# First version of a fused pre-norm GNN layer in raw Bass: node transform, edge gather and windowed segment sum, out-of-window fallback, output projection

A Trainium2 kernel in raw Bass, reviewed for correctness before it was run.

## The reference

~~~python
import numpy as np
import jax
import jax.numpy as jnp
def _softmax(x, axis=-1):
    return jax.nn.softmax(x, axis=axis)
def _gelu(x):
    return jax.nn.gelu(x, approximate=True)
def _silu(x):
    return jax.nn.silu(x)
def _sigmoid(x):
    return jax.nn.sigmoid(x)
def _layernorm(x, axis=-1, eps=1e-05):
    m = jnp.mean(x, axis=axis, keepdims=True)
    v = jnp.var(x, axis=axis, keepdims=True)
    return (x - m) / jnp.sqrt(v + eps)
def _scatter_add(tgt, idx, src, axis=0):
    return tgt.at[idx].add(src)
def _segment_sum(src, seg, n):
    return jax.ops.segment_sum(src, seg, n)
kernel_name = 'mk_gnn_preln_d1_gnn_r8_a29f98'
def setup_inputs(seed: int=0):
    np.random.seed(seed)
    _w = jnp.asarray
    def _rec_inputs():
        import jax
        import jax.numpy as jnp
        _gk = jax.random.key(seed)
        x = -8.776e-05 + 1 * jax.random.normal(jax.random.fold_in(_gk, 1), (6250, 256), jnp.float32)
        _s = jax.random.randint(jax.random.fold_in(_gk, 2), (100000,), 0, 6250, jnp.int32)
        _d = jax.random.randint(jax.random.fold_in(_gk, 3), (100000,), 0, 6250, jnp.int32)
        _loop = jnp.arange(6250, dtype=jnp.int32)
        src = jnp.concatenate([_s, _d, _loop])
        dst = jnp.concatenate([_d, _s, _loop])
        _o = jnp.argsort(dst, stable=True)
        src = src[_o]
        dst = dst[_o]
        edge_attr_128 = -0.000128692 + 0.999872 * jax.random.normal(jax.random.fold_in(_gk, 11), (206250, 128), jnp.float32)
        return (x, src, dst, edge_attr_128)
    x, src, dst, edge_attr_128 = _rec_inputs()
    def _L0_gnn_setup():
        import jax, jax.numpy as jnp
        import numpy as np
        N_NODES = 2500
        N_EDGES = 40000
        NODE_DIM = 256
        EDGE_DIM = 128
        key = jax.random.key(seed)
        ks = jax.random.split(key, 10)
        s_n = 1.0 / np.sqrt(NODE_DIM)
        s_e = 1.0 / np.sqrt(EDGE_DIM)
        return {'node_features': jax.random.normal(ks[0], (N_NODES, NODE_DIM), jnp.float32), 'edge_features': jax.random.normal(ks[1], (N_EDGES, EDGE_DIM), jnp.float32), 'edge_indices': jax.random.randint(ks[2], (N_EDGES, 2), 0, N_NODES, jnp.int64), 'W_node': jax.random.uniform(ks[3], (NODE_DIM, NODE_DIM), jnp.float32, -s_n, s_n), 'b_node': jax.random.uniform(ks[4], (NODE_DIM,), jnp.float32, -s_n, s_n), 'W_edge': jax.random.uniform(ks[5], (EDGE_DIM, NODE_DIM), jnp.float32, -s_e, s_e), 'b_edge': jax.random.uniform(ks[6], (NODE_DIM,), jnp.float32, -s_e, s_e), 'W_out': jax.random.uniform(ks[7], (NODE_DIM, NODE_DIM), jnp.float32, -s_n, s_n), 'b_out': jax.random.uniform(ks[8], (NODE_DIM,), jnp.float32, -s_n, s_n)}
    _L0_gnn_all = _L0_gnn_setup()
    _L0_gnn_in = {k: v for k, v in _L0_gnn_all.items() if k in ('W_node', 'b_node', 'W_edge', 'b_edge', 'W_out', 'b_out')}
    del _L0_gnn_all
    return {'x': x, 'src': src, 'dst': dst, 'edge_attr_128': edge_attr_128, 'L0_gnn_W_node': _L0_gnn_in['W_node'], 'L0_gnn_b_node': _L0_gnn_in['b_node'], 'L0_gnn_W_edge': _L0_gnn_in['W_edge'], 'L0_gnn_b_edge': _L0_gnn_in['b_edge'], 'L0_gnn_W_out': _L0_gnn_in['W_out'], 'L0_gnn_b_out': _L0_gnn_in['b_out']}
def reference(x, src, dst, edge_attr_128, L0_gnn_W_node, L0_gnn_b_node, L0_gnn_W_edge, L0_gnn_b_edge, L0_gnn_W_out, L0_gnn_b_out):
    import jax
    import jax.numpy as jnp
    def _L0_gnn_ref(node_features, edge_features, edge_indices, W_node, b_node, W_edge, b_edge, W_out, b_out):
        import jax, jax.numpy as jnp
        import numpy as np
        N_NODES = 2500
        N_EDGES = 40000
        NODE_DIM = 256
        EDGE_DIM = 128
        node_t = node_features @ W_node + b_node
        edge_t = edge_features @ W_edge + b_edge
        src = edge_indices[:, 0]
        dst = edge_indices[:, 1]
        messages = node_t[src] * edge_t
        aggregated = jax.ops.segment_sum(messages, dst, num_segments=node_features.shape[0])
        return aggregated @ W_out + b_out
    edge_index_t = jnp.stack([src, dst], axis=1)
    h = jnp.maximum(_layernorm(x, axis=-1), 0.0)
    x = x + _L0_gnn_ref(h, edge_attr_128, edge_index_t, L0_gnn_W_node, L0_gnn_b_node, L0_gnn_W_edge, L0_gnn_b_edge, L0_gnn_W_out, L0_gnn_b_out)
    return x
_drawn_inputs = setup_inputs
def setup_inputs(seed=0):
    import zlib
    import numpy as np
    out = dict(_drawn_inputs(seed))
    spreads = {}
    factors = {}
    for name, (base, spread) in spreads.items():
        noise = np.random.default_rng([zlib.crc32(name.encode()), seed]).standard_normal(out[name].shape)
        drawn = base * np.exp(spread * noise) if base else spread * noise
        out[name] = jnp.asarray(drawn.astype(out[name].dtype))
    for name, factor in factors.items():
        out[name] = (out[name] * factor).astype(out[name].dtype)
    return out
~~~

## The kernel

A first version; none has passed the check yet.

The kernel normalises the nodes, stores `h @ W_node + b_node` to a DRAM table, then walks the dst-sorted edges in 202 groups of 1024. For each group it gathers source rows, multiplies them by the projected edge features, and sums them into a 64-node window with a one-hot matmul that is added into `aggT`. A maximum over all edges that fall outside their window becomes `far_flag`, and a slow path runs only when that flag is positive. The output projection and the residual follow, with every engine ordered by hand-written semaphores and the bias added through a three-part bf16 split.

~~~python
import numpy as np
def gnn_program(nc, x, src, dst, edge_attr, w_node, b_node, w_edge, b_edge, w_out, b_out, out):
    import concourse.bass as bass
    from concourse import mybir
    from contextlib import ExitStack
    F32, BF16, I32 = mybir.dt.float32, mybir.dt.bfloat16, mybir.dt.int32
    ALU = mybir.AluOpType
    ACT = mybir.ActivationFunctionType
    AX = mybir.AxisListType
    P = 128
    N, D = x.shape
    E, K = edge_attr.shape
    H = D // P
    EPS = 1e-5
    TPG = 8
    GE = TPG * P
    G = -(-E // GE)
    GF = E // GE
    GTAIL = E - GF * GE
    WIN = 64
    NT = -(-N // P)
    NTAIL = N - (NT - 1) * P
    NQ = -(-NT // 4)
    NPAIR = NT // 2
    BW = 512
    NB = -(-N // BW)
    AW = NB * BW
    assert G % 2 == 0 and NT % 8 == 1 and AW >= N + WIN and GTAIL > 0
    ctx = ExitStack()
    with ctx:
        def sb(name, shape, dt=F32):
            return ctx.enter_context(nc.sbuf_tensor(name, shape, dt))
        def ps(name, shape, dt=F32):
            return ctx.enter_context(nc.psum_tensor(name, shape, dt))
        def sem(name):
            return ctx.enter_context(nc.semaphore(name))
        node_table = nc.dram_tensor("node_table", (N, D), F32, kind="Internal").ap()
        x_sb = sb("x_sb", [P, NQ * 4 * D])
        aggT = sb("aggT", [P, H, AW])
        gathered = sb("gathered", [P, 2, TPG, D])
        h_sb = gathered[:, :, 0:4, :]
        e_sb = sb("e_sb", [P, 2, TPG * K])
        eT_sb = sb("eT_sb", [P, 2, 4, P])
        msg = sb("msg", [P, 4, 2, D])
        sel = sb("sel", [P, 2, TPG, WIN])
        src_all = sb("src_all", [P, G + 2, TPG], I32)
        src_stage = sb("src_stage", [P, 2, TPG], I32)
        dst_all = sb("dst_all", [P, G, TPG], I32)
        dst_f = sb("dst_f", [P, G, TPG])
        rel = sb("rel", [P, G, TPG])
        far = dst_all[:, :, :].bitcast(F32)
        base_f = sb("base_f", [P, G])
        base_i = sb("base_i", [1, G], I32)
        wn_sb = sb("wn_sb", [P, H, D])
        we_sb = sb("we_sb", [P, D])
        wo_sb = sb("wo_sb", [P, H, D])
        ident = sb("ident", [P, P])
        iota_w = sb("iota_w", [P, BW])
        ones = sb("ones", [P, P])
        ones3 = sb("ones3", [3, P], BF16)
        b_row = sb("b_row", [1, 3, D])
        b_part = sb("b_part", [1, 3, 3, D], BF16)
        b_rest = sb("b_rest", [1, 2, 3, D])
        bias3 = sb("bias3", [3, 3, D], BF16)
        eps_col = sb("eps_col", [P, 1])
        stat = sb("stat", [P, 2, 4, 6])
        mv = sb("mv", [P, 2, 4, 2])
        std = sb("std", [P, 2, 4])
        rstd = sb("rstd", [P, 2, 4])
        nmr = sb("nmr", [P, 2, 4])
        farmax = sb("farmax", [P, 1])
        farmax1 = sb("farmax1", [1, 1])
        far_flag = sb("far_flag", [1, 1], I32)
        s_idx = sb("s_idx", [P, 3], I32)
        s_f = sb("s_f", [P, 8])
        ps_T = [ps(f"ps_T{i}", [P, 4, P]) for i in range(2)]
        ps_E = [ps(f"ps_E{i}", [P, 2, D]) for i in range(2)]
        ps_A = [ps(f"ps_A{i}", [P, H, 256]) for i in range(2)]
        ps_B = [ps(f"ps_B{i}", [P, BW]) for i in range(2)]
        consts_set = sem("consts_set")
        ident_zero = sem("ident_zero")
        weights_loaded = sem("weights_loaded")
        bias_loaded = sem("bias_loaded")
        bias_split = sem("bias_split")
        bias3_loaded = sem("bias3_loaded")
        idx_set = sem("idx_set")
        src_loaded = sem("src_loaded")
        dst_loaded = sem("dst_loaded")
        prep = sem("prep")
        base_ready = sem("base_ready")
        farT_ready = sem("farT_ready")
        farmax_ready = sem("farmax_ready")
        flag_ready = sem("flag_ready")
        x_loaded = [sem(f"x_loaded{z}") for z in range(2)]
        stats_done = sem("stats_done")
        moments_done = sem("moments_done")
        std_done = sem("std_done")
        rstd_done = sem("rstd_done")
        scale_ready = sem("scale_ready")
        h_ready = sem("h_ready")
        h_turned = sem("h_turned")
        hT_ready = sem("hT_ready")
        node_mm = sem("node_mm")
        node_copied = sem("node_copied")
        node_stored = [sem(f"node_stored{z}") for z in range(2)]
        e_loaded = [sem(f"e_loaded{z}") for z in range(2)]
        idx_staged = sem("idx_staged")
        gather_turn = sem("gather_turn")
        rows_landed = [[sem(f"rows_landed{s}{h}") for h in range(2)] for s in range(2)]
        e_turned = sem("e_turned")
        eT_ready = sem("eT_ready")
        edge_mm = sem("edge_mm")
        msg_ready = sem("msg_ready")
        sel_ready = sem("sel_ready")
        seg_done = sem("seg_done")
        flushed = sem("flushed")
        g_go = sem("g_go")
        g_loaded = sem("g_loaded")
        g_turn = sem("g_turn")
        g_rows = sem("g_rows")
        g_eT = sem("g_eT")
        g_eTc = sem("g_eTc")
        g_mm = sem("g_mm")
        g_chain = sem("g_chain")
        g_sel = sem("g_sel")
        g_sum = sem("g_sum")
        g_add = sem("g_add")
        agg_final = sem("agg_final")
        aT_ready = sem("aT_ready")
        out_mm = sem("out_mm")
        out_ready = sem("out_ready")
        out_stored = [sem(f"out_stored{z}") for z in range(2)]
        FIRST = 0
        node_pairs_total = NPAIR + 1
        def xt(t, n=1):
            return x_sb[:, bass.ds(t * D, n * D)]
        def rows_of(ap, first, tiles):
            return ap[bass.ds(first * P, tiles * P), :].rearrange("(t p) d -> p t d", p=P)
        block = ctx.enter_context(nc.Block())
        @block.sync
        def _(sp):
            sp.dma_start(b_row[0:1, 0, :], b_node.rearrange("(a d) -> a d", a=1)).then_inc(bias_loaded, 16)
            sp.dma_start(b_row[0:1, 1, :], b_edge.rearrange("(a d) -> a d", a=1)).then_inc(bias_loaded, 16)
            sp.dma_start(b_row[0:1, 2, :], b_out.rearrange("(a d) -> a d", a=1)).then_inc(bias_loaded, 16)
            sp.dma_start(wn_sb[:], w_node.rearrange("(h p) d -> p h d", p=P)).then_inc(weights_loaded, 16)
            sp.wait_ge(bias_split, 5)
            for k in range(3):
                sp.dma_start(bias3[k:k + 1, :, :], b_part[0:1, k, :, :]).then_inc(bias3_loaded, 16)
            sp.dma_start(we_sb[:], w_edge).then_inc(weights_loaded, 16)
            sp.dma_start(wo_sb[:], w_out.rearrange("(h p) d -> p h d", p=P)).then_inc(weights_loaded, 16)
            sp.wait_ge(idx_set, 2)
            tp, tr = GTAIL // TPG, GTAIL % TPG
            for arr, tile, landed in ((src, src_all, src_loaded), (dst, dst_all, dst_loaded)):
                sp.dma_start(tile[:, 0:GF, :], arr[0:GF * GE].rearrange("(g p j) -> p g j", p=P, j=TPG)
                             ).then_inc(landed, 16)
                sp.dma_start(tile[0:tp, GF, :], arr[GF * GE:GF * GE + tp * TPG].rearrange("(p j) -> p j", j=TPG)
                             ).then_inc(landed, 16)
                sp.dma_start(tile[tp:tp + 1, GF, 0:tr], arr[E - tr:E].rearrange("(p j) -> p j", p=1)
                             ).then_inc(landed, 16)
            for s in range(2):
                sp.dma_start(e_sb[:, s, :], edge_attr[s * GE:(s + 1) * GE, :].rearrange("(p j) k -> p (j k)", j=TPG)
                             ).then_inc(e_loaded[s], 16)
            def store_pair(i, u):
                v = 4 * i + u
                sp.wait_ge(node_copied, v + 1)
                sp.dma_start(rows_of(node_table, 2 * v, 2), msg[:, u % 2, :, :]).then_inc(node_stored[u % 2], 16)
            for u in range(4):
                store_pair(0, u)
            with sp.Fori(1, NPAIR // 4) as i:
                for u in range(4):
                    store_pair(i, u)
            sp.wait_ge(node_copied, NPAIR + 1)
            sp.dma_start(node_table[N - NTAIL:N, :], msg[0:NTAIL, 0, 0, :]).then_inc(node_stored[0], 16)
            def load_edges(i, s):
                g = 2 * i + s
                sp.wait_ge(e_turned, 2 * g - 2)
                sp.dma_start(e_sb[:, s, :], edge_attr[bass.ds(g * GE, GE), :].rearrange("(p j) k -> p (j k)", j=TPG)
                             ).then_inc(e_loaded[s], 16)
            with sp.Fori(1, G // 2 - 1) as i:
                load_edges(i, 0)
                load_edges(i, 1)
            load_edges(G // 2 - 1, 0)
            sp.wait_ge(e_turned, 2 * (G - 1) - 2)
            sp.dma_start(e_sb[0:tp, 1, :], edge_attr[GF * GE:GF * GE + tp * TPG, :].rearrange("(p j) k -> p (j k)", j=TPG)
                         ).then_inc(e_loaded[1], 16)
            sp.dma_start(e_sb[tp:tp + 1, 1, 0:tr * K], edge_attr[E - tr:E, :].rearrange("(p j) k -> p (j k)", p=1)
                         ).then_inc(e_loaded[1], 16)
            sp.wait_ge(flag_ready, 1)
            flag = sp.value_load(far_flag[0:1, 0:1], min_val=0, max_val=N)
            with sp.If(flag > 0):
                def load_tile(g, j, n):
                    tau = g * TPG + j
                    e0 = g * GE + j * P
                    sp.wait_ge(g_go, tau + 1)
                    sp.dma_start(e_sb[0:n, 0, 0:K], edge_attr[bass.ds(e0, n), :]).then_inc(g_loaded, 16)
                    sp.dma_start(s_idx[0:n, 0:1], src[bass.ds(e0, n)].rearrange("(p a) -> p a", a=1)).then_inc(g_loaded, 16)
                    sp.dma_start(s_idx[0:n, 1:2], dst[bass.ds(e0, n)].rearrange("(p a) -> p a", a=1)).then_inc(g_loaded, 16)
                    sp.dma_start(s_idx[:, 2:3], dst[bass.ds(g * GE, 1)].rearrange("(p a) -> p a", a=1)
                                 .to_broadcast([P, 1])).then_inc(g_loaded, 16)
                with sp.Fori(0, GF) as g:
                    with sp.Fori(0, TPG) as j:
                        load_tile(g, j, P)
                for j in range(-(-GTAIL // P)):
                    load_tile(GF, j, min(P, GTAIL - j * P))
            def store_out(i, u):
                v = 4 * i + u
                sp.wait_ge(out_ready, v + 1)
                sp.dma_start(rows_of(out, 2 * v, 2), msg[:, u % 2, :, :]).then_inc(out_stored[u % 2], 16)
            for u in range(4):
                store_out(0, u)
            with sp.Fori(1, NPAIR // 4) as i:
                for u in range(4):
                    store_out(i, u)
            sp.wait_ge(out_ready, NPAIR + 1)
            sp.dma_start(out[N - NTAIL:N, :], msg[0:NTAIL, 0, 0, :]).then_inc(out_stored[0], 16)
            sp.wait_ge(out_stored[0], 16 * (NPAIR // 2 + 1))
            sp.wait_ge(out_stored[1], 16 * (NPAIR // 2))
        @block.gpsimd
        def _(pool):
            def load_x(i, z):
                w = 2 * i + z
                pool.dma_start(xt(4 * w, 4).rearrange("p (t d) -> p t d", d=D), rows_of(x, 4 * w, 4)
                               ).then_inc(x_loaded[z], 16)
            load_x(0, 0)
            load_x(0, 1)
            pool.memset(ident[:], 0.0).then_inc(ident_zero, 1)
            pool.memset(ones[:], 1.0).then_inc(consts_set, 1)
            pool.memset(ones3[:], 1.0).then_inc(consts_set, 1)
            pool.memset(eps_col[:], EPS).then_inc(consts_set, 1)
            pool.wait_ge(ident_zero, 1)
            pool.affine_select(out=ident[:], in_=ident[:], compare_op=ALU.not_equal, fill=1.0, base=0,
                               pattern=[[-1, P]], channel_multiplier=1).then_inc(consts_set, 1)
            pool.memset(src_all[:], 0).then_inc(idx_set, 1)
            pool.memset(dst_all[:], -1).then_inc(idx_set, 1)
            pool.memset(x_sb[:, (NT - 1) * D:], 0.0).then_inc(consts_set, 1)
            pool.iota(iota_w[:], pattern=[[1, BW]], base=0, channel_multiplier=0,
                      allow_small_or_imprecise_dtypes=True).then_inc(consts_set, 1)
            with pool.Fori(1, NQ // 2) as i:
                for z in range(2):
                    pool.wait_ge(x_loaded[z], 16 * i)
                    pool.sem_inc(gather_turn, 1)
                    load_x(i, z)
            pool.wait_ge(consts_set, 6)
            pool.wait_ge(x_loaded[0], 16 * (NQ // 2))
            pool.dma_start(x_sb[0:NTAIL, (NT - 1) * D:NT * D], x[N - NTAIL:N, :]).then_inc(x_loaded[0], 16)
            pool.memset(aggT[:], 0.0).then_inc(consts_set, 1)
            pool.wait_ge(node_stored[0], 16 * (NPAIR // 2 + 1))
            pool.wait_ge(node_stored[1], 16 * (NPAIR // 2))
            def gather(i, s):
                pool.wait_ge(idx_staged, 2 * i + s + 1)
                pool.sem_inc(gather_turn, 1)
                for j in range(TPG):
                    pool.indirect_dma_start(out=gathered[:, s, j, :], out_offset=None, in_=node_table,
                                            in_offset=bass.IndirectOffsetOnAxis(ap=src_stage[:, s, j:j + 1], axis=0)
                                            ).then_inc(rows_landed[s][j // 4], 16)
            gather(0, 0)
            gather(0, 1)
            with pool.Fori(1, G // 2) as i:
                gather(i, 0)
                gather(i, 1)
            pool.wait_ge(flag_ready, 1)
            flag = pool.value_load(far_flag[0:1, 0:1], min_val=0, max_val=N)
            with pool.If(flag > 0):
                def gather_tile(tau):
                    pool.wait_ge(g_loaded, 64 * (tau + 1))
                    pool.sem_inc(g_turn, 1)
                    pool.indirect_dma_start(out=gathered[:, 0, 0, :], out_offset=None, in_=node_table,
                                            in_offset=bass.IndirectOffsetOnAxis(ap=s_idx[:, 0:1], axis=0)
                                            ).then_inc(g_rows, 16)
                with pool.Fori(0, -(-E // P)) as tau:
                    gather_tile(tau)
        @block.scalar
        def _(act):
            def deviation(i, z):
                act.wait_ge(moments_done, 2 * i + z + 1)
                nc.scalar.activation(std[:, z, :], mv[:, z, :, 1], ACT.Sqrt, bias=eps_col[:, 0:1]).then_inc(std_done, 1)
            def normalise(i, z):
                w = 2 * i + z
                act.wait_ge(scale_ready, w + 1)
                if not (isinstance(i, int) and i == FIRST):
                    act.wait_ge(h_turned, 2 * w - 2)
                for t in range(4):
                    last = nc.scalar.activation(h_sb[:, z, t, :], xt(4 * w + t), ACT.Relu,
                                                bias=nmr[:, z, t:t + 1], scale=rstd[:, z, t:t + 1])
                last.then_inc(h_ready, 1)
            def copy_hT(i, u):
                v = 4 * i + u
                act.wait_ge(h_turned, v + 1)
                if not (isinstance(i, int) and i == FIRST and u < 2):
                    act.wait_ge(node_mm, v - 1)
                nc.scalar.copy(eT_sb[:, u % 2, :, :], ps_T[u % 2][:]).then_inc(hT_ready, 1)
            def node_iteration(i):
                for z in range(2):
                    nz, ni = (1, i) if z == 0 else (0, i + 1)
                    copy_hT(i, 2 * z)
                    deviation(ni, nz)
                    copy_hT(i, 2 * z + 1)
                    normalise(ni, nz)
            act.wait_ge(consts_set, 6)
            deviation(0, 0)
            normalise(0, 0)
            node_iteration(0)
            with act.Fori(1, NPAIR // 4) as i:
                node_iteration(i)
            act.wait_ge(h_turned, NPAIR + 1)
            act.wait_ge(node_mm, NPAIR - 1)
            nc.scalar.copy(eT_sb[:, 0, 0:H, :], ps_T[0][:, 0:H, :]).then_inc(hT_ready, 1)
            def copy_eT(i, u):
                k = 4 * i + u
                act.wait_ge(e_turned, k + 1)
                if isinstance(i, int) and i == FIRST and u < 2:
                    act.wait_ge(node_mm, NPAIR + 1)
                else:
                    act.wait_ge(edge_mm, 2 * k - 2)
                nc.scalar.copy(eT_sb[:, u % 2, :, :], ps_T[u % 2][:]).then_inc(eT_ready, 1)
            for u in range(4):
                copy_eT(0, u)
            with act.Fori(1, G // 2) as i:
                for u in range(4):
                    copy_eT(i, u)
            act.wait_ge(flag_ready, 1)
            flag = act.value_load(far_flag[0:1, 0:1], min_val=0, max_val=N)
            with act.If(flag > 0):
                with act.Fori(0, -(-E // P)) as tau:
                    act.wait_ge(g_eT, tau + 1)
                    nc.scalar.copy(eT_sb[:, 0, 0, :], ps_T[0][:, 0, :]).then_inc(g_eTc, 1)
            act.wait_ge(agg_final, 1)
            def stage_agg(i, u):
                v = 4 * i + u
                if not (isinstance(i, int) and i == FIRST and u < 2):
                    act.wait_ge(out_mm, v - 1)
                nc.scalar.copy(eT_sb[:, u % 2, :, :].rearrange("p (h t) n -> p h (t n)", h=H),
                               aggT[:, :, bass.ds(2 * P * v, 2 * P)]).then_inc(aT_ready, 1)
            for u in range(4):
                stage_agg(0, u)
            with act.Fori(1, NPAIR // 4) as i:
                for u in range(4):
                    stage_agg(i, u)
            act.wait_ge(out_mm, NPAIR - 1)
            nc.scalar.copy(eT_sb[:, 0, :, :].rearrange("p (h t) n -> p h (t n)", h=H),
                           aggT[:, :, 2 * P * NPAIR:2 * P * (NPAIR + 1)]).then_inc(aT_ready, 1)
        @block.vector
        def _(dve):
            dve.wait_ge(bias_loaded, 48)
            nc.vector.tensor_copy(b_part[0:1, 0, :, :], b_row[:]).then_inc(bias_split, 1)
            dve.wait_ge(bias_split, 1)
            nc.vector.tensor_tensor(b_rest[0:1, 0, :, :], b_row[:], b_part[0:1, 0, :, :], ALU.subtract).then_inc(bias_split, 1)
            dve.wait_ge(bias_split, 2)
            nc.vector.tensor_copy(b_part[0:1, 1, :, :], b_rest[0:1, 0, :, :]).then_inc(bias_split, 1)
            dve.wait_ge(bias_split, 3)
            nc.vector.tensor_tensor(b_rest[0:1, 1, :, :], b_rest[0:1, 0, :, :], b_part[0:1, 1, :, :], ALU.subtract
                                    ).then_inc(bias_split, 1)
            dve.wait_ge(bias_split, 4)
            nc.vector.tensor_copy(b_part[0:1, 2, :, :], b_rest[0:1, 1, :, :]).then_inc(bias_split, 1)
            def statistics(i, z):
                w = 2 * i + z
                dve.wait_ge(x_loaded[z], 16 * (i + 1))
                if not (isinstance(i, int) and i == FIRST):
                    dve.wait_ge(std_done, w - 1)
                for t in range(4):
                    last = nc.vector.bn_stats(stat[:, z, t, :], xt(4 * w + t))
                last.then_inc(stats_done, 1)
                dve.wait_ge(stats_done, w + 1)
                for t in range(4):
                    last = nc.vector.bn_aggr(mv[:, z, t, :], stat[:, z, t, :])
                last.then_inc(moments_done, 1)
                dve.wait_ge(std_done, w + 1)
                if not (isinstance(i, int) and i == FIRST):
                    dve.wait_ge(h_ready, w - 1)
                nc.vector.reciprocal(rstd[:, z, :], std[:, z, :]).then_inc(rstd_done, 1)
                dve.wait_ge(rstd_done, w + 1)
                nc.vector.scalar_tensor_tensor(out=nmr[:, z, :], in0=mv[:, z, :, 0], scalar=-1.0, in1=rstd[:, z, :],
                                               op0=ALU.mult, op1=ALU.mult).then_inc(scale_ready, 1)
            def copy_nodes(i, u):
                v = 4 * i + u
                dve.wait_ge(node_mm, v + 1)
                if not (isinstance(i, int) and i == FIRST and u < 2):
                    dve.wait_ge(node_stored[u % 2], 16 * (2 * i + u // 2))
                nc.vector.tensor_copy(msg[:, u % 2, :, :], ps_E[u % 2][:]).then_inc(node_copied, 1)
            def node_iteration(i):
                for z in range(2):
                    nz, ni = (1, i) if z == 0 else (0, i + 1)
                    statistics(ni, nz)
                    copy_nodes(i, 2 * z)
                    copy_nodes(i, 2 * z + 1)
            dve.wait_ge(consts_set, 5)
            statistics(0, 0)
            node_iteration(0)
            with dve.Fori(1, NPAIR // 4) as i:
                node_iteration(i)
            dve.wait_ge(node_mm, NPAIR + 1)
            dve.wait_ge(node_stored[0], 16 * (NPAIR // 2))
            nc.vector.tensor_copy(msg[:, 0, 0, :], ps_E[0][:, 0, :]).then_inc(node_copied, 1)
            dve.wait_ge(src_loaded, 48)
            for s in range(2):
                nc.vector.tensor_copy(src_stage[:, s, :], src_all[:, s, :]).then_inc(idx_staged, 1)
            dve.wait_ge(dst_loaded, 48)
            nc.vector.tensor_copy(dst_f[:], dst_all[:]).then_inc(prep, 1)
            dve.wait_ge(base_ready, 1)
            nc.vector.tensor_copy(base_f[:], ps_B[0][:, 0:G]).then_inc(prep, 1)
            dve.wait_ge(prep, 2)
            nc.vector.tensor_tensor(rel[:], dst_f[:], base_f[:].unsqueeze(2).to_broadcast([P, G, TPG]), ALU.subtract
                                    ).then_inc(prep, 1)
            def one_hot(i, s):
                g = 2 * i + s
                if not (isinstance(i, int) and i == FIRST):
                    dve.wait_ge(seg_done, 4 * g - 4)
                nc.vector.tensor_tensor(sel[:, s, :, :],
                                        iota_w[:, 0:WIN].unsqueeze(1).to_broadcast([P, TPG, WIN]),
                                        rel[:, bass.ds(g, 1), :].rearrange("p a j -> p (a j)").unsqueeze(2)
                                        .to_broadcast([P, TPG, WIN]),
                                        ALU.is_equal).then_inc(sel_ready, 1)
            def multiply(i, s, q):
                m = 8 * i + 4 * s + q
                if q % 2 == 0:
                    dve.wait_ge(rows_landed[s][q // 2], 64 * (i + 1))
                dve.wait_ge(edge_mm, m + 1)
                if not (isinstance(i, int) and i == FIRST and s == 0):
                    dve.wait_ge(seg_done, m - 3)
                nc.vector.tensor_tensor(msg[:, q, :, :], ps_E[q % 2][:], gathered[:, s, 2 * q:2 * q + 2, :], ALU.mult
                                        ).then_inc(msg_ready, 1)
            def flush(g, slot):
                base = dve.value_load(base_i[0:1, bass.ds(g, 1)], min_val=0, max_val=N - 1)
                dve.wait_ge(seg_done, 4 * g + 4)
                dve.wait_ge(flushed, g + 1)
                nc.vector.tensor_tensor(aggT[:, :, bass.ds(base, WIN)], aggT[:, :, bass.ds(base, WIN)],
                                        ps_A[slot][:, :, 0:WIN], ALU.add).then_inc(flushed, 1)
            def stage_indices(i, s):
                nc.vector.tensor_copy(src_stage[:, s, :],
                                      src_all[:, bass.ds(2 * i + s + 2, 1), :].rearrange("p a j -> p (a j)")
                                      ).then_inc(idx_staged, 1)
            def edge_iteration(i):
                first = isinstance(i, int) and i == FIRST
                for s in range(2):
                    one_hot(i, s)
                    multiply(i, s, 0)
                    if not (first and s == 0):
                        flush(2 * i + s - 1, 1 - s)
                    multiply(i, s, 1)
                    multiply(i, s, 2)
                    multiply(i, s, 3)
                    dve.wait_ge(msg_ready, 8 * i + 4 * s + 4)
                    stage_indices(i, s)
            nc.vector.tensor_copy(base_i[0:1, :], dst_f[0:1, :, 0]).then_inc(prep, 1)
            dve.wait_ge(prep, 4)
            dve.wait_ge(consts_set, 7)
            nc.vector.tensor_scalar(far, rel[:], 0.0, float(WIN - 1), ALU.max, ALU.min).then_inc(prep, 1)
            dve.wait_ge(prep, 5)
            nc.vector.tensor_tensor(far, far, rel[:], ALU.not_equal).then_inc(prep, 1)
            dve.wait_ge(prep, 6)
            nc.vector.scalar_tensor_tensor(out=far, in0=dst_f[:], scalar=1.0, in1=far, op0=ALU.add, op1=ALU.mult
                                           ).then_inc(prep, 1)
            dve.wait_ge(prep, 7)
            nc.vector.tensor_reduce(farmax[:], far.rearrange("p g j -> p (g j)"), AX.X, ALU.max).then_inc(farmax_ready, 1)
            dve.wait_ge(farT_ready, 1)
            nc.vector.tensor_reduce(farmax1[:], ps_B[1][0:1, 0:P], AX.X, ALU.max).then_inc(prep, 1)
            dve.wait_ge(prep, 8)
            nc.vector.tensor_copy(far_flag[:], farmax1[:]).then_inc(flag_ready, 1)
            nc.vector.sem_inc(flushed, 1)
            edge_iteration(0)
            with dve.Fori(1, G // 2) as i:
                edge_iteration(i)
            flush(G - 1, 1)
            dve.wait_ge(flushed, G + 1)
            dve.wait_ge(flag_ready, 1)
            flag = dve.value_load(far_flag[0:1, 0:1], min_val=0, max_val=N)
            with dve.If(flag > 0):
                CH = 9
                def far_tile(tau):
                    done = [0]
                    def link(ins):
                        done[0] += 1
                        ins.then_inc(g_chain, 1)
                        dve.wait_ge(g_chain, CH * tau + done[0])
                    dve.wait_ge(g_loaded, 64 * (tau + 1))
                    link(nc.vector.tensor_copy(s_f[:, 0:2], s_idx[:, 1:3]))
                    link(nc.vector.tensor_tensor(s_f[:, 2:3], s_f[:, 0:1], s_f[:, 1:2], ALU.subtract))
                    link(nc.vector.tensor_scalar(s_f[:, 3:4], s_f[:, 2:3], 0.0, float(WIN - 1), ALU.max, ALU.min))
                    link(nc.vector.tensor_tensor(s_f[:, 3:4], s_f[:, 3:4], s_f[:, 2:3], ALU.not_equal))
                    link(nc.vector.tensor_scalar(s_f[:, 4:5], s_f[:, 0:1], 1.0, s_f[:, 3:4], ALU.add, ALU.mult))
                    link(nc.vector.tensor_scalar(s_f[:, 5:6], s_f[:, 4:5], -1.0, None, ALU.add))
                    dve.wait_ge(g_mm, tau + 1)
                    dve.wait_ge(g_rows, 16 * (tau + 1))
                    link(nc.vector.tensor_tensor(msg[:, 0, 0, :], ps_E[0][:, 0, :], gathered[:, 0, 0, :], ALU.mult))
                    with dve.Fori(0, NB) as b:
                        k = tau * NB + b
                        nc.vector.tensor_scalar(sel[:, 0, :, :].rearrange("p j w -> p (j w)"), iota_w[:],
                                                s_f[:, 5:6], None, ALU.is_equal).then_inc(g_sel, 1)
                        dve.wait_ge(g_sel, 2 * k + 1)
                        nc.vector.tensor_scalar(s_f[:, 5:6], s_f[:, 5:6], -float(BW), None, ALU.add).then_inc(g_sel, 1)
                        dve.wait_ge(g_sel, 2 * k + 2)
                        dve.wait_ge(g_sum, k + 1)
                        for h in range(H):
                            last = nc.vector.tensor_tensor(aggT[:, h, bass.ds(b * BW, BW)], aggT[:, h, bass.ds(b * BW, BW)],
                                                           ps_B[h][:], ALU.add)
                        last.then_inc(g_add, 1)
                        dve.wait_ge(g_add, k + 1)
                    link(nc.vector.memset(s_idx[:, 0:1], 0))
                    link(nc.vector.memset(s_idx[:, 1:2], -1))
                    nc.vector.sem_inc(g_go, 1)
                nc.vector.sem_inc(g_go, 1)
                with dve.Fori(0, -(-E // P)) as tau:
                    far_tile(tau)
            nc.vector.sem_inc(agg_final, 1)
            def add_residual(i, u):
                v = 4 * i + u
                dve.wait_ge(out_mm, v + 1)
                if not (isinstance(i, int) and i == FIRST and u < 2):
                    dve.wait_ge(out_stored[u % 2], 16 * (2 * i + u // 2))
                nc.vector.tensor_tensor(msg[:, u % 2, :, :].rearrange("p t d -> p (t d)"),
                                        ps_E[u % 2][:].rearrange("p t d -> p (t d)"), xt(2 * v, 2), ALU.add
                                        ).then_inc(out_ready, 1)
            for u in range(4):
                add_residual(0, u)
            with dve.Fori(1, NPAIR // 4) as i:
                for u in range(4):
                    add_residual(i, u)
            dve.wait_ge(out_mm, NPAIR + 1)
            dve.wait_ge(out_stored[0], 16 * (NPAIR // 2))
            nc.vector.tensor_tensor(msg[:, 0, 0, :], ps_E[0][:, 0, :], xt(NT - 1), ALU.add).then_inc(out_ready, 1)
        @block.tensor
        def _(pe):
            def bias(dst_ps, which, stop=False):
                nc.tensor.matmul(dst_ps, ones3[:], bias3[:, which, :], start=True, stop=stop)
            def turn_h(i, u):
                v = 4 * i + u
                if u % 2 == 0:
                    pe.wait_ge(h_ready, 2 * i + u // 2 + 1)
                if not (isinstance(i, int) and i == FIRST and u < 2):
                    pe.wait_ge(hT_ready, v - 1)
                for t in range(2):
                    for h in range(H):
                        last = nc.tensor.transpose(ps_T[u % 2][:, 2 * t + h, :],
                                                   h_sb[:, u // 2, 2 * (u % 2) + t, h * P:(h + 1) * P], ident[:])
                last.then_inc(h_turned, 1)
            def node_product(i, u, tiles=2):
                v = 4 * i + u
                pe.wait_ge(hT_ready, v + 1)
                if not (isinstance(i, int) and i == FIRST and u < 2):
                    pe.wait_ge(node_copied, v - 1)
                for t in range(tiles):
                    bias(ps_E[u % 2][:, t, :], 0)
                    for h in range(H):
                        last = nc.tensor.matmul(ps_E[u % 2][:, t, :], eT_sb[:, u % 2, 2 * t + h, :], wn_sb[:, h, :],
                                                start=False, stop=(h == H - 1))
                last.then_inc(node_mm, 1)
            def node_iteration(i):
                for z in range(2):
                    turn_h(i, 2 * z)
                    turn_h(i, 2 * z + 1)
                    node_product(i, 2 * z)
                    node_product(i, 2 * z + 1)
            pe.wait_ge(consts_set, 6)
            pe.wait_ge(bias3_loaded, 48)
            pe.wait_ge(weights_loaded, 48)
            node_iteration(0)
            with pe.Fori(1, NPAIR // 4) as i:
                node_iteration(i)
            pe.wait_ge(h_ready, NQ)
            pe.wait_ge(hT_ready, NPAIR - 1)
            for h in range(H):
                last = nc.tensor.transpose(ps_T[0][:, h, :], h_sb[:, 0, 0, h * P:(h + 1) * P], ident[:])
            last.then_inc(h_turned, 1)
            node_product(NPAIR // 4, 0, tiles=1)
            pe.wait_ge(prep, 1)
            nc.tensor.matmul(ps_B[0][:, 0:G], ones[0:1, :], dst_f[0:1, :, 0], start=True, stop=True).then_inc(base_ready, 1)
            def turn_edges(i, u):
                k = 4 * i + u
                s = u // 2
                if u % 2 == 0:
                    if isinstance(i, int) and i == G // 2 - 1 and s == 1:
                        pe.wait_ge(e_loaded[s], 16 * (i + 2))
                    else:
                        pe.wait_ge(e_loaded[s], 16 * (i + 1))
                if isinstance(i, int) and i == FIRST and u < 2:
                    pe.wait_ge(hT_ready, NPAIR + 1)
                else:
                    pe.wait_ge(eT_ready, k - 1)
                for t in range(4):
                    j = 4 * (u % 2) + t
                    last = nc.tensor.transpose(ps_T[u % 2][:, t, :], e_sb[:, s, j * K:(j + 1) * K], ident[:])
                last.then_inc(e_turned, 1)
            def edge_product(i, u, r):
                m = 8 * i + 2 * u + r
                if r == 0:
                    pe.wait_ge(eT_ready, 4 * i + u + 1)
                if isinstance(i, int) and i == FIRST and u == 0:
                    pe.wait_ge(node_copied, NPAIR + 1)
                else:
                    pe.wait_ge(msg_ready, m - 1)
                for t in range(2):
                    bias(ps_E[r][:, t, :], 1)
                    last = nc.tensor.matmul(ps_E[r][:, t, :], eT_sb[:, u % 2, 2 * r + t, :], we_sb[:],
                                            start=False, stop=True)
                last.then_inc(edge_mm, 1)
            def sum_pair(i, u, r):
                m = 8 * i + 2 * u + r
                s, q = u // 2, 2 * (u % 2) + r
                g = 2 * i + s
                if q == 0:
                    pe.wait_ge(sel_ready, g + 1)
                    if not (isinstance(i, int) and i == FIRST):
                        pe.wait_ge(flushed, g)
                pe.wait_ge(msg_ready, m + 1)
                for t in range(2):
                    for h in range(H):
                        last = nc.tensor.matmul(ps_A[s][:, h, 0:WIN], msg[:, q, t, h * P:(h + 1) * P],
                                                sel[:, s, 2 * q + t, :],
                                                start=(q == 0 and t == 0 and h == 0),
                                                stop=(q == 3 and t == 1), skip_group_check=True)
                last.then_inc(seg_done, 1)
            def edge_iteration(i):
                for u in range(4):
                    turn_edges(i, u)
                    pi, pu = (i, u - 1) if u else (i - 1, 3)
                    if not (isinstance(i, int) and i == FIRST and u == 0):
                        sum_pair(pi, pu, 0)
                        sum_pair(pi, pu, 1)
                    edge_product(i, u, 0)
                    edge_product(i, u, 1)
            edge_iteration(0)
            pe.wait_ge(farmax_ready, 1)
            nc.tensor.transpose(ps_B[1][0:1, 0:P], farmax[:], ident[:]).then_inc(farT_ready, 1)
            with pe.Fori(1, G // 2 - 1) as i:
                edge_iteration(i)
            edge_iteration(G // 2 - 1)
            sum_pair(G // 2 - 1, 3, 0)
            sum_pair(G // 2 - 1, 3, 1)
            pe.wait_ge(flag_ready, 1)
            flag = pe.value_load(far_flag[0:1, 0:1], min_val=0, max_val=N)
            with pe.If(flag > 0):
                with pe.Fori(0, -(-E // P)) as tau:
                    pe.wait_ge(g_loaded, 64 * (tau + 1))
                    nc.tensor.transpose(ps_T[0][:, 0, :], e_sb[:, 0, 0:K], ident[:]).then_inc(g_eT, 1)
                    pe.wait_ge(g_eTc, tau + 1)
                    bias(ps_E[0][:, 0, :], 1)
                    nc.tensor.matmul(ps_E[0][:, 0, :], eT_sb[:, 0, 0, :], we_sb[:], start=False, stop=True
                                     ).then_inc(g_mm, 1)
                    with pe.Fori(0, NB) as b:
                        pe.wait_ge(g_sel, 2 * (tau * NB + b) + 1)
                        for h in range(H):
                            last = nc.tensor.matmul(ps_B[h][:], msg[:, 0, 0, h * P:(h + 1) * P],
                                                    sel[:, 0, :, :].rearrange("p j w -> p (j w)"), start=True, stop=True)
                        last.then_inc(g_sum, 1)
            def out_product(i, u, tiles=2):
                v = 4 * i + u
                pe.wait_ge(aT_ready, v + 1)
                if not (isinstance(i, int) and i == FIRST and u < 2):
                    pe.wait_ge(out_ready, v - 1)
                for t in range(tiles):
                    bias(ps_E[u % 2][:, t, :], 2)
                    for h in range(H):
                        last = nc.tensor.matmul(ps_E[u % 2][:, t, :], eT_sb[:, u % 2, 2 * h + t, :], wo_sb[:, h, :],
                                                start=False, stop=(h == H - 1))
                last.then_inc(out_mm, 1)
            for u in range(4):
                out_product(0, u)
            with pe.Fori(1, NPAIR // 4) as i:
                for u in range(4):
                    out_product(i, u)
            out_product(NPAIR // 4, 0, tiles=1)
_INS = ["x", "src", "dst", "edge_attr_128", "L0_gnn_W_node", "L0_gnn_b_node", "L0_gnn_W_edge", "L0_gnn_b_edge",
        "L0_gnn_W_out", "L0_gnn_b_out"]
def kernel(x, src, dst, edge_attr_128, L0_gnn_W_node, L0_gnn_b_node, L0_gnn_W_edge, L0_gnn_b_edge, L0_gnn_W_out,
           L0_gnn_b_out):
    import concourse.bacc as bacc
    from concourse import mybir
    from concourse.bass_utils import run_bass_kernel_spmd as run
    nc = bacc.Bacc("TRN2", target_bir_lowering=False, num_devices=1)
    values = (x, src, dst, edge_attr_128, L0_gnn_W_node, L0_gnn_b_node, L0_gnn_W_edge, L0_gnn_b_edge, L0_gnn_W_out,
              L0_gnn_b_out)
    arrays = {f"in_{n}": np.ascontiguousarray(a) for n, a in zip(_INS, values)}
    args = [nc.dram_tensor(n, a.shape, mybir.dt.from_np(a.dtype), kind="ExternalInput").ap() for n, a in arrays.items()]
    out = nc.dram_tensor("out", tuple(x.shape), mybir.dt.float32, kind="ExternalOutput").ap()
    gnn_program(nc, *args, out)
    return run(nc, [arrays], core_ids=[0]).results[0]["out"]
~~~

## The check

The check is the build for the chip, then a run in the instruction-level simulator with its race detector on. The run must end, and the outputs must be finite and agree with the reference within bounds. The ways it can end:

A. it passes
B. a data race: two accesses to the same memory (SBUF, PSUM or DRAM) that nothing orders, a PSUM bank conflict among them
C. a semaphore race: a wait that different increments can meet, or an increment or clear that is not ordered with a wait and can change what the wait sees
D. deadlock or hang: instructions wait on each other for ever, whether the build finds the cycle, the simulator stops, or the run times out
E. NaN or inf turns up in an output or on the way
F. wrong values: finite, but they differ from the reference by more than the check allows
G. a read of memory that was never written or still holds another tile's data, or an access out of bounds
H. the build refuses the kernel: no space, an operand or instruction that the hardware rules do not allow, or a check of the builder such as low-precision accumulation
I. the chip stops the program with an error

## The review, before the run

**Sizes.** The constants are G=202, GF=201, GTAIL=426, NT=49, NTAIL=106, NQ=13, NPAIR=24, AW=6656, so the assert holds. SBUF comes to about 199,000 bytes per partition, under the roughly 208 KiB usable. The eight PSUM tensors take one 2 KiB bank each. About 60 semaphores are declared.

**Node phase.**
- `h_turned >= 2w-2`, `hT_ready >= v-1`, `node_mm >= v-1` and `node_copied >= v-1` each release a two-deep slot after the correct earlier user.
- `node_stored[u%2] >= 16*(2*i+u//2)` leaves one store in flight per semaphore. The totals of 208 and 192 match Pool's waits.
- The last quad (w=12) waits for `x_loaded[0]` at 112, which is six loads plus the tail. The memset of tiles 48 to 51 is ordered first by `consts_set >= 6`.
- DVE read-after-write pairs (`stats_done`, `rstd_done`, `bias_split`) all have waits.
- `h_sb` aliases `gathered`, but Pool gathers only after every node store has landed.

**Edge phase counts.**
- `e_turned >= 2g-2`, `edge_mm >= 2k-2`, `msg_ready >= m-1`, `seg_done >= m-3` and `flushed >= g` are correct.
- The two tail loads give `e_loaded[1]` = 1632 = 16*(100+2).
- `src_stage` is rewritten only after both `rows_landed` halves of that group.
- `sum_pair` sets start once per bank and group. The h=1 half then finds its written-bits clear and overwrites, the first idiom of the Trainium skill's PSUM page.

**Values.** Padding has dst -1, so its one-hot row is zero and its far term is (−1+1)·1 = 0. With about 33 edges per node, a group spans about 31 nodes, so the 64-node window holds. A flush ends at most at column 6249+64, inside `aggT`.

**Order between PE and DVE where the edge phase starts.** This place deserves the least trust. DVE's program runs in this sequence:
1. `tensor_reduce(farmax[:], ...).then_inc(farmax_ready, 1)`
2. `dve.wait_ge(farT_ready, 1)`
3. `farmax1`, then `far_flag`
4. `edge_iteration(0)`

PE's program runs in this sequence:
1. `edge_iteration(0)`
2. `pe.wait_ge(farmax_ready, 1)`
3. `nc.tensor.transpose(ps_B[1][0:1, 0:P], farmax[:], ident[:]).then_inc(farT_ready, 1)`

PE's first edge iteration, taken step by step:
- At u=0 it turns four tiles and issues edge products 0 and 1. These need only `e_loaded[0]`, `hT_ready`, `eT_ready` and `node_copied`, so `edge_mm` reaches 2.
- At u=1 it turns four more tiles, so `e_turned` reaches 2, and enters `sum_pair(0, 0, 0)`.
- That call executes `pe.wait_ge(sel_ready, g + 1)` with g=0, so it needs `sel_ready >= 1`.

The only increment of `sel_ready` is in DVE's `one_hot`, first called from DVE's `edge_iteration(0)`. DVE cannot reach it, because it is held at `farT_ready >= 1`. The only increment of `farT_ready` is the PE transpose placed after PE's whole `edge_iteration(0)`. Each engine waits for an increment that lies behind the other's wait.

Nothing else can break the cycle, and the other engines drain into it:
- ACT has done `copy_eT` 0 and 1, then needs `e_turned >= 3`.
- Pool has issued gathers for groups 0 and 1, then needs `idx_staged >= 3`.
- SP reloads group 2, since `e_turned` is 2, then needs 4 for group 3.

The cycle does not depend on data or timing. The transpose would have to precede PE's first `sum_pair`, or DVE would have to finish the flag after its own first edge iteration.

**Could something fail earlier?** No race, uninitialised read or ambiguous wait turned up in the node phase or in the DVE prep chain. The `prep` counts 1 to 8 are all DVE's own and in order. `base_ready` does not join the cycle, since PE issues that matmul before any edge work. The remaining risk is a builder objection to some less usual operand, such as dynamic waits, `value_load` on PE, or the nested loops in the far path.

Chances: A 1%, B 3%, C 2%, D 86%, E 1%, F 1%, G 1%, H 5%, I 0%.

Forecast: D.

## The result

The version deadlocked.

~~~text
DeadlockException: Deadlock detected!
simulate(): machine quiescent with 7 timeline(s) still parked — deadlock:
  core 0 I-1083: parked on SemWait { wait: SyncWait { sync_type: semaphore, id: 111, ant_name: Some("farT_ready"), wait_mode: sem_ge_imm, wait_value: Some(1), wait_reg: None }, receive_overhead_ns: 7 }
  core 0 I-1085: parked on DeviceAcquire { device: Engine { engine: DVE, component: WAIT_STAGE }, role: OTHER, parts: DeviceParts { mask: 65535, mode: 0 } }
  core 0 I-1086: parked on DeviceAcquire { device: Engine { engine: DVE, component: WAIT_STAGE }, role: OTHER, parts: DeviceParts { mask: 65535, mode: 0 } }
  core 0 I-1665: parked on SemWait { wait: SyncWait { sync_type: semaphore, id: 140, ant_name: Some("sel_ready"), wait_mode: sem_ge_imm, wait_value: Some(1), wait_reg: None }, receive_overhead_ns: 12 }
  core 0 I-2184: parked on SemWait { wait: SyncWait { sync_type: semaphore, id: 136, ant_name: Some("e_turned"), wait_mode: sem_ge_reg, wait_value: None, wait_reg: Some("SP_tmp_161") }, receive_overhead_ns: 0 }
  core 0 I-451: parked on SemWait { wait: SyncWait { sync_type: semaphore, id: 130, ant_name: Some("idx_staged"), wait_mode: sem_ge_reg, wait_value: None, wait_reg: Some("Pool_tmp_448") }, receive_overhead_ns: 8 }
  core 0 I-711: parked on SemWait { wait: SyncWait { sync_type: semaphore, id: 136, ant_name: Some("e_turned"), wait_mode: sem_ge_imm, wait_value: Some(3), wait_reg: None }, receive_overhead_ns: 4 }
  Core 0: DVE waits for PE, PE waits for DVE.
  The program has branches, so an instruction said to be still to come may never run.
  Core 0: DVE is stuck at I-1083 (TensorReduce, kernel.py:456): farT_ready (Sem111) is 0 and must be >= 1. PE I-1741 (Matmult, kernel.py:623) would add 1, but comes 62 instructions after I-1665, where PE is stuck.
  Core 0: PE is stuck at I-1665 (EventSemaphore, just before kernel.py:607): sel_ready (Sem140) is 0 and must be >= 1. DVE I-1087 (TensorTensor, kernel.py:408) would add 1, but comes 3 instructions after I-1083, where DVE is stuck; 3 more instructions would add to it.
  Core 0: SP is stuck at I-2184 (FusedRegOps, just before kernel.py:177): e_turned (Sem136) is 2 and must be >= 4. PE I-1691 (Matmult, kernel.py:581) would add 1, but comes 22 instructions after I-1665, where PE is stuck; 9 more instructions would add to it.
  Core 0: PL is stuck at I-451 (EventSemaphore, just before kernel.py:253): idx_staged (Sem130) is 2 and must be >= 3. DVE I-1099 (TensorCopy, kernel.py:429) would add 1, but comes 10 instructions after I-1083, where DVE is stuck; 3 more instructions would add to it.
[cut]
~~~

## The repair

A later version passed the same check. Against the failing version:

~~~diff
--- before.py
+++ after.py
@@ -106,6 +106,7 @@
         e_loaded = [sem(f"e_loaded{z}") for z in range(2)]
         idx_staged = sem("idx_staged")
         gather_turn = sem("gather_turn")
+        vector_turn = sem("vector_turn")
         rows_landed = [[sem(f"rows_landed{s}{h}") for h in range(2)] for s in range(2)]
         e_turned = sem("e_turned")
         eT_ready = sem("eT_ready")
@@ -361,6 +362,7 @@
                     last = nc.vector.bn_stats(stat[:, z, t, :], xt(4 * w + t))
                 last.then_inc(stats_done, 1)
                 dve.wait_ge(stats_done, w + 1)
+                dve.sem_inc(vector_turn, 1)
                 for t in range(4):
                     last = nc.vector.bn_aggr(mv[:, z, t, :], stat[:, z, t, :])
                 last.then_inc(moments_done, 1)
@@ -444,6 +446,9 @@
             nc.vector.tensor_copy(base_i[0:1, :], dst_f[0:1, :, 0]).then_inc(prep, 1)
             dve.wait_ge(prep, 4)
             dve.wait_ge(consts_set, 7)
+            nc.vector.sem_inc(flushed, 1)
+            edge_iteration(0)
+            dve.wait_ge(prep, 4)
             nc.vector.tensor_scalar(far, rel[:], 0.0, float(WIN - 1), ALU.max, ALU.min).then_inc(prep, 1)
             dve.wait_ge(prep, 5)
             nc.vector.tensor_tensor(far, far, rel[:], ALU.not_equal).then_inc(prep, 1)
@@ -452,16 +457,14 @@
                                            ).then_inc(prep, 1)
             dve.wait_ge(prep, 7)
             nc.vector.tensor_reduce(farmax[:], far.rearrange("p g j -> p (g j)"), AX.X, ALU.max).then_inc(farmax_ready, 1)
+            with dve.Fori(1, G // 2) as i:
+                edge_iteration(i)
+            flush(G - 1, 1)
+            dve.wait_ge(flushed, G + 1)
             dve.wait_ge(farT_ready, 1)
             nc.vector.tensor_reduce(farmax1[:], ps_B[1][0:1, 0:P], AX.X, ALU.max).then_inc(prep, 1)
             dve.wait_ge(prep, 8)
             nc.vector.tensor_copy(far_flag[:], farmax1[:]).then_inc(flag_ready, 1)
-            nc.vector.sem_inc(flushed, 1)
-            edge_iteration(0)
-            with dve.Fori(1, G // 2) as i:
-                edge_iteration(i)
-            flush(G - 1, 1)
-            dve.wait_ge(flushed, G + 1)
             dve.wait_ge(flag_ready, 1)
             flag = dve.value_load(far_flag[0:1, 0:1], min_val=0, max_val=N)
             with dve.If(flag > 0):
@@ -482,6 +485,7 @@
                     dve.wait_ge(g_mm, tau + 1)
                     dve.wait_ge(g_rows, 16 * (tau + 1))
                     link(nc.vector.tensor_tensor(msg[:, 0, 0, :], ps_E[0][:, 0, :], gathered[:, 0, 0, :], ALU.mult))
+                    dve.sem_inc(vector_turn, 1)
                     with dve.Fori(0, NB) as b:
                         k = tau * NB + b
                         nc.vector.tensor_scalar(sel[:, 0, :, :].rearrange("p j w -> p (j w)"), iota_w[:],
@@ -619,13 +623,13 @@
                     edge_product(i, u, 0)
                     edge_product(i, u, 1)
             edge_iteration(0)
-            pe.wait_ge(farmax_ready, 1)
-            nc.tensor.transpose(ps_B[1][0:1, 0:P], farmax[:], ident[:]).then_inc(farT_ready, 1)
             with pe.Fori(1, G // 2 - 1) as i:
                 edge_iteration(i)
             edge_iteration(G // 2 - 1)
             sum_pair(G // 2 - 1, 3, 0)
             sum_pair(G // 2 - 1, 3, 1)
+            pe.wait_ge(farmax_ready, 1)
+            nc.tensor.transpose(ps_B[1][0:1, 0:P], farmax[:], ident[:]).then_inc(farT_ready, 1)
             pe.wait_ge(flag_ready, 1)
             flag = pe.value_load(far_flag[0:1, 0:1], min_val=0, max_val=N)
             with pe.If(flag > 0):
~~~

## Which parts matter

Each of these was run through the same check:

- the repair without its part at lines 364 to 364 (from `for t in range(4):`) of the failing version: passed the check
- the repair without its part at lines 485 to 485 (from `with dve.Fori(0, NB) as b:`) of the failing version: passed the check
- the repair without its part at lines 622 to 629 (from `pe.wait_ge(farmax_ready, 1)`) of the failing version: passed the check
- only the part of the repair at lines 447 to 455 (from `nc.vector.tensor_scalar(far, rel[:], 0.0, float(WIN - 1), ALU.max, ALU`) of the failing version: failed with a data race ("RaceCondition: Single-core race (core 0) / WRITE(msg) without proper synchronization with prior op WRITE(msg) which is DVE instruction #1588, but this WRITE is only synchronized with DVE instructions through #1585. / Prior Instruction I-1310 : DVE TensorTensor wait:S[edge_mm]>=1 out=[dt.float32@msg_set:[[2048, 128], [1, 512]]] in=[dt.float32@ps_E0_set:[[512, 128], [1, 512]], dt.float32@gathered_set:[[4096, 128], [1, 512]]] op=AluOpType.mult  update:S[msg_ready]++1")
- the repair without its part at lines 459 to 464 (from `nc.vector.sem_inc(flushed, 1)`) of the failing version: failed with a data race ("RaceCondition: Single-core race (core 0) / WRITE(msg) without proper synchronization with prior op WRITE(msg) which is DVE instruction #1588, but this WRITE is only synchronized with DVE instructions through #1585. / Prior Instruction I-1315 : DVE TensorTensor wait:S[edge_mm]>=1 out=[dt.float32@msg_set:[[2048, 128], [1, 512]]] in=[dt.float32@ps_E0_set:[[512, 128], [1, 512]], dt.float32@gathered_set:[[4096, 128], [1, 512]]] op=AluOpType.mult  update:S[msg_ready]++1")
- only the part of the repair at lines 109 to 109 (from `rows_landed = [[sem(f"rows_landed{s}{h}") for h in range(2)] for s in `) of the failing version: deadlocked, as before

## Why

**Code order on the two engines.** In the vector program of the failing version the order is:
1. the farmax `tensor_reduce`, which ends in `.then_inc(farmax_ready, 1)`
2. `dve.wait_ge(farT_ready, 1)`
3. the `farmax1` reduction and the `far_flag` copy
4. `nc.vector.sem_inc(flushed, 1)`
5. `edge_iteration(0)`, whose first instruction is the `one_hot` that increments `sel_ready`

In the tensor program the order is:
1. `edge_iteration(0)`, which at u=1 enters `sum_pair(0, 0, 0)` and executes `pe.wait_ge(sel_ready, g + 1)` with g=0
2. `pe.wait_ge(farmax_ready, 1)`
3. the transpose of `farmax` with `.then_inc(farT_ready, 1)`

`farT_ready` has no other increment, and every other increment of `sel_ready` is a later `one_hot` in DVE's own program. DVE at step 2 needs PE's step 3. PE at step 1 needs DVE's step 5. Each increment lies behind the other engine's wait.

**How the message follows.** DVE is stuck at I-1083 with `farT_ready` 0, and the PE increment comes 62 instructions after the point where PE is stuck. PE is stuck at I-1665 with `sel_ready` 0, and the DVE increment comes 3 instructions after I-1083. The rest are victims. PE turned edges for u=0 and u=1, so `e_turned` is 2. SP passed g=2, which needs 2, and waits at g=3, which needs 2·3−2 = 4. The wait for `e_turned` at 3 is `copy_eT(0, 2)`. Pool waits for `idx_staged` 3, where only the two initial stagings were done.

**What cures it.** The vector reorder does. It moves the `flushed` increment and `edge_iteration(0)` ahead of the far chain, and the remaining edge loop ahead of `dve.wait_ge(farT_ready, 1)`. PE then receives `sel_ready` without any flag work. This removes the cycle itself. The `flushed` increment has to move too, because `flush(0, 0)` inside `edge_iteration(0)` waits for `flushed >= 1`.

The move consists of two parts, the insertions at 447 to 455 and the deletions at 459 to 464. With the insertions alone, or with the whole repair minus the deletions, the old block still runs, so the edges are walked twice. Both runs fail with the same race on `msg`. Counting DVE's compute instructions puts 1586 before the second walk. Its `one_hot` is then #1587 and its `multiply(0, 0, 0)` is #1588, the prior write that the message names. The second walk's waits use counts that the first walk has already reached, so they hold nothing back. The later write is not shown.

Reaching #1588 also means that DVE had passed the `farT_ready` wait. In the insertions-only run PE's transpose was still in its old place, so the insertions alone end the deadlock.

**What does not matter.** Moving the two PE lines is not needed, since the repair without 622 to 629 passed. With DVE's `edge_iteration(0)` ahead of the chain, the old position is already safe. The `vector_turn` increments at 364 and 485 can each be left out, and the declaration at 109 alone deadlocks as before.

**Not settled.** Not run: the two vector parts with nothing else; both `vector_turn` increments left out together; the extra `dve.wait_ge(prep, 4)` left out, though its count is already met there. By the code, two smaller edits would also break this cycle, both not run:
- move only the `flushed` increment and `edge_iteration(0)` above the chain
- put PE's two lines before its `edge_iteration(0)`

## On a chip

Yes: both waits depend on increments that neither engine can reach, whatever the data or timing, so the kernel would never finish. The Trainium skill's page "Debugging Trainium Hangs" lists an unsatisfiable set of semaphore waits as a cause of kernel-level hangs. No chip run is shown.

## The review in hindsight

The forecast was right, and the named cycle is the tool's. The deciding step was writing out both programs in code order around `farT_ready` and `sel_ready`, then asking for each semaphore where its only increment stands. Following PE through u=0 and u=1 with counts gave `e_turned` 2, which also predicted two side waits exactly: SP needing 4 for group 3, and the wait for `e_turned` 3. Pool needing `idx_staged` 3 was named too; it follows from DVE's two initial stagings.

Of the two cures it offered, finishing the flag after DVE's own first edge iteration agrees with the run that kept PE's old order and passed. The other, moving the transpose before PE's first `sum_pair`, has not been run. No real flaw shows: the 5% kept for a build refusal did not come about, and the passing repair leaves the rest of the kernel almost untouched.

## What to carry to other kernels

When a one-off handshake between two engines is placed beside a pipelined loop, write both programs in code order and check, for each wait, that its increment does not lie behind a wait the other engine can satisfy only later. Look hardest at a prologue whose answer from the other engine comes after that engine's first loop trip: check that the trip needs nothing that the prologue holds back.

When a block is moved, delete the old copy in the same edit. Cumulative semaphore counts that the first copy has reached hold nothing back in the second, and here that turned a deadlock into a data race.
